# A change to a kernel

A Trainium2 kernel in raw Bass. Each change is traced through the code before it is run; then its result is given, and at the end why.

## The kernel

This version passes the check below. Parts that the changes do not touch are left out, as marked.

~~~python
import numpy as np
import concourse.bass as bass
from concourse import mybir
F32 = mybir.dt.float32
BF16 = mybir.dt.bfloat16
F16 = mybir.dt.float16
I32 = mybir.dt.int32
ALU = mybir.AluOpType
ACT = mybir.ActivationFunctionType
AX = mybir.AxisListType.X
P = 128
D = 128
J = 8
H = 2
JH = J // H
GE = P * J
W = 40
WW = 512
NT = 125
TC = 5
CN = NT * TC
QN = 8
QT = 4
QG = 4
HN = 50
CB = HN * QN
GW = QG * QN
DG = 10
HP = 10
NP_ = HN // HP
ROUND = 12582912.0
EPS = 1e-5
CH = (19, 8)
SQ = ((4, 15), (4,))
RT = ((6, 17), (6,))
def program(nc, x, src, dst, ea, eps, We, be, W1, b1, bn_g, bn_b, bn_rm, bn_rv, W2, b2, ln_g, ln_b,
            Wm, Wself, out):
    N = x.shape[0]
    E = src.shape[0]
    G = -(-E // GE)
    PAIRS = G // 2
    assert G == 2 * PAIRS and N % (2 * CN) == 0
    DUP = G * GE - E
    CPAIRS = N // (2 * CN)
    NW = -(-N // WW)
    NPAD = NW * WW
    assert NPAD >= N + W
    KT = E // P
    KREM = E - KT * P
    KC = -(-(KT + 1) // P)
    KPAD = KC * P
    KFULL = KT // P
    NQ = QG * G
    DC = 10
    assert HN * NT == N and DC * CN == N and DC * 2 * DG * GW >= N and NQ * QN >= N and KREM > 0
    x2_dram = nc.dram_tensor("x2_rows", (N, D), F32, kind="Internal").ap()
    counts = nc.dram_tensor("counts", (G, P, HN * GW), F16, kind="Internal").ap()
    from contextlib import ExitStack
    ctx = ExitStack()
    with ctx:
        def sb(name, shape, dt=F32):
            return ctx.enter_context(nc.sbuf_tensor(name, shape, dt))
        def ps(name, shape):
            return ctx.enter_context(nc.psum_tensor(name, shape, F32))
        def sem(name):
            return ctx.enter_context(nc.semaphore(name))
        acc = sb("acc", [P, NPAD])
        iota = sb("iota", [P, NPAD])
# ... lines 69 to 85 left out
        be3 = sb("be3", [3, D], BF16)
        ones3 = sb("ones3", [3, P], BF16)
        reg = sb("reg", [P, 5760])
        Rh = [reg[:, n * 800:(n + 1) * 800].bitcast(BF16).rearrange("p (t c) -> p t c", t=QT) for n in range(2)]
        cbuf = [reg[:, 1600 + b * 800:2400 + b * 800].bitcast(F16).rearrange("p (t n) -> p t n", t=HN)
                for b in range(2)]
        Lh = [reg[:, 3200 + n * 256:3456 + n * 256].bitcast(BF16).rearrange("p (t c) -> p t c", t=QT)
              for n in range(2)]
        ea_sb = [reg[:, 3712 + b * 1024:4736 + b * 1024].rearrange("p (j d) -> p j d", j=J) for b in range(2)]
        z = reg[0:NT, 0:2560].rearrange("p (s t d) -> p s t d", s=4, t=TC)
        rest = reg[0:NT, 2560:3840].rearrange("p (s t d) -> p s t d", s=2, t=TC)
        hT = reg[:, 3840:4465].rearrange("p (t n) -> p t n", t=TC)
        aT = reg[:, 4480:5105].rearrange("p (t n) -> p t n", t=TC)
        srci = [sb(f"srci{b}", [P, J], I32) for b in range(2)]
        dsti = [sb(f"dsti{b}", [P, J], I32) for b in range(2)]
        xg = [sb(f"xg{b}", [P, J, D]) for b in range(2)]
        mix = sb("mix", [P, 9600])
        parts = mix[0:NT, :].bitcast(BF16).rearrange("p (s t d) -> p s t d", s=3, t=HN)
        lo_all = mix[:, 0:KPAD]
        kk_all = mix[:, KPAD:2 * KPAD]
        bq_all = mix[:, 2 * KPAD:3 * KPAD]
        at = 3 * KPAD
        eaT = [mix[:, at + h * 512:at + h * 512 + 512].rearrange("p (j e) -> p j e", j=JH) for h in range(H)]
        at += 1024
        pre = [mix[:, at + h * 512:at + h * 512 + 512].rearrange("p (j e) -> p j e", j=JH) for h in range(H)]
        at += 1024
        msg = [mix[:, at + h * 512:at + h * 512 + 512].rearrange("p (j e) -> p j e", j=JH) for h in range(H)]
        assert at + 1024 <= 9600
        big = sb("big", [P, 12800])
        drow = big[:, 0:KPAD]
        srow = big[:, KPAD:2 * KPAD]
        drow_i, srow_i = drow.bitcast(I32), srow.bitcast(I32)
        drow_f = big[:, 2 * KPAD:3 * KPAD]
        srow_f = big[:, 3 * KPAD:4 * KPAD]
        iota8 = big[:, 4 * KPAD:4 * KPAD + NQ]
        below = big[:, 4 * KPAD + NQ:4 * KPAD + NQ + KC * NQ // 2].bitcast(BF16).rearrange("p (c q) -> p c q", c=KC)
        assert 4 * KPAD + NQ + KC * NQ // 2 <= 12800
        piece = [big[:, k * 1600:(k + 1) * 1600].bitcast(F16).rearrange("p (g t n) -> p g t n", g=DG, t=HP)
                 for k in range(NP_)]
        whot = big[:, 0:J * WW].rearrange("p (j w) -> p j w", j=J)
        ones_col = sb("ones_col", [P, 1], BF16)
        starts = sb("starts", [1, NQ], I32)
        starts_f = sb("starts_f", [1, NQ])
        tab = sb("tab", [P, CB], F16)
        tab0 = sb("tab0", [P, P], F16)
        key = [sb(f"key{n}", [P, 2, QT]) for n in range(2)]
        found = sb("found", [P, QT])
        fcol = sb("fcol", [P, 2])
        rel = sb("rel", [P, J])
        relm = sb("relm", [P, 2, J])
# ... lines 136 to 150 left out
        psC2 = ps("psC", [P, 8, D])
        psN = psC2
        psC = [psC2[:, 4 * n:4 * n + 4, :].rearrange("p a b -> p (a b)")[:, 0:CB] for n in range(2)]
        psS = [psM2[0:1, 4 * n:4 * n + 4, :].rearrange("p a b -> p (a b)")[:, 0:NQ // 2] for n in range(2)]
        s_const = sem("s_const")
        s_ioc = sem("s_ioc")
# ... lines 157 to 170 left out
        s_rel = sem("s_rel")
        s_hot = sem("s_hot")
        s_seg = sem("s_seg")
        s_acc = sem("s_acc")
# ... lines 175 to 194 left out
        e_nm = sem("e_nm")
        e_bl = sem("e_bl")
        e_cnt = sem("e_cnt")
        e_st = sem("e_st")
        c_key = sem("c_key")
        c_hot = sem("c_hot")
        c_mm = sem("c_mm")
# ... lines 202 to 219 left out
        s_through = sem("s_through")
        s_acc0 = sem("s_acc0")
# ... lines 222 to 227 left out
        block = ctx.enter_context(nc.Block())
        def later(value):
            return not isinstance(value, int) or value > 0
        def edges(t, off):
            return t[bass.ds(off, GE)].rearrange("(p j) -> p j", j=J)
        def attrs(off):
            return ea[bass.ds(off, GE), :].rearrange("(p j) d -> p (j d)", j=J)
        def group_offset(i, b, last):
            return E - GE if last and b == 1 else i * (2 * GE) + b * GE
        def node_rows(t, c):
            return t[bass.ds(c * CN, CN), :].rearrange("(t p) d -> p t d", p=NT)
        SMALL = 3 + 2 + 6 + 3 + 1
        @block.sync
        def _(sp):
            sp.wait_ge(e_clr, 2)
            cut = KFULL * P * P
            for rows_i, t in ((drow_i, dst), (srow_i, src)):
                sp.dma_start(rows_i[:, 0:KFULL * P].rearrange("p (c e) -> p c e", c=KFULL),
                             t[0:cut].rearrange("(c p e) -> p c e", p=P, e=P)).then_inc(e_row, 16)
                sp.dma_start(rows_i[0:KT - KFULL * P, KFULL * P:KPAD],
                             t[cut:KT * P].rearrange("(p e) -> p e", e=P)).then_inc(e_row, 16)
                sp.dma_start(rows_i[KT - KFULL * P:KT - KFULL * P + 1, KFULL * P:KFULL * P + KREM],
                             t[KT * P:E].rearrange("(o e) -> o e", o=1)).then_inc(e_row, 16)
            for k, w in enumerate((We, W1, W2)):
                sp.dma_start(wrow[:, k, :], w).then_inc(s_const, 16)
            sp.dma_start(Wm_sb[:, :], Wm).then_inc(s_const, 16)
            sp.dma_start(Ws_sb[:, :], Wself).then_inc(s_const, 16)
            for k, v in enumerate((b1, bn_g, bn_b, bn_rm, bn_rv)):
                sp.dma_start(cols[:, k:k + 1], v.rearrange("(p o) -> p o", o=1)).then_inc(s_const, 16)
            sp.dma_start(cols[:, 5:6], eps.rearrange("(a o) -> a o", o=1).broadcast_to([P, 1])).then_inc(s_const, 16)
            for k, v in enumerate((b2, ln_g, ln_b)):
                sp.dma_start(rows[:, k, :], v.rearrange("(o d) -> o d", o=1).broadcast_to([P, D])).then_inc(s_const, 16)
            sp.dma_start(be_row[:, 0, :], be.rearrange("(o d) -> o d", o=1)).then_inc(s_const, 16)
            sp.wait_ge(s_prep, 5)
            for k in range(3):
                sp.dma_start(be3[k:k + 1, :], be_part[0:1, k, :]).then_inc(s_be, 16)
            def load(i, b, last):
                off = group_offset(i, b, last)
                if later(16 * J * i):
                    sp.wait_ge(s_xg[b], 16 * J * i)
                sp.sem_inc(s_through, 1)
                if later(2 * i + b - 1):
                    sp.wait_ge(s_acc, 2 * i + b - 1)
                sp.dma_start(srci[b][:, :], edges(src, off)).then_inc(s_ix[b], 16)
                sp.dma_start(dsti[b][:, :], edges(dst, off)).then_inc(s_ea[b], 16)
                if later(H * i):
                    sp.wait_ge(s_tr[b], H * i)
                sp.dma_start(ea_sb[b][:, :, :].rearrange("p j d -> p (j d)"), attrs(off)).then_inc(s_ea[b], 16)
# ... lines 276 to 282 left out
            def general_loads(l, sp_off, g):
                if later(g * NW):
                    sp.wait_ge(g_acc[l], g * NW)
                sp.dma_start(srci[0][:, :], edges(src, sp_off)).then_inc(g_in[l], 16)
                sp.dma_start(dsti[0][:, :], edges(dst, sp_off)).then_inc(g_in[l], 16)
                if l == 0:
                    sp.dma_start(ea_sb[0][:, :, :].rearrange("p j d -> p (j d)"), attrs(sp_off)).then_inc(g_in[l], 16)
            def general(l):
                sp.wait_ge((s_flag, s_flag2)[l], 1)
                v = sp.value_load((flag, flag2)[l][0:1, 0:1], min_val=0, max_val=1)
                with sp.If(v == 1):
                    general_loads(l, 0, 0)
                    with sp.Fori(1, G - 1) as g:
                        general_loads(l, g * GE, g)
                    general_loads(l, E - GE, G - 1)
# ... lines 298 to 300 left out
                def step(i):
                    for b in range(2):
                        c = i * 2 + b
                        if later(16 * i):
                            sp.wait_ge(n_out[l][b], 16 * i)
                        sp.dma_start(xc[b][:, :, :], node_rows(source, c)).then_inc(n_x[l][b], 16)
                    for b in range(2):
                        c = i * 2 + b
                        sp.wait_ge(n_ch[l], c * CH[l] + CH[l])
                        sp.dma_start(node_rows(target, c), oc[b][:, :, :]).then_inc(n_out[l][b], 16)
# ... lines 311 to 318 left out
            def dense_loads(c):
                for h in range(2):
                    for k in range(NP_):
                        if later(c * (2 * NP_) + (h * NP_ + k - NP_ + 1)):
                            sp.wait_ge(p_us, c * (2 * NP_) + (h * NP_ + k - NP_ + 1))
                        sp.dma_start(piece[k][:, :, :, :],
                                     counts[bass.ds(c * (2 * DG) + h * DG, DG), :, k * HP * GW:(k + 1) * HP * GW]
                                     .rearrange("g p (t n) -> p g t n", t=HP)).then_inc(p_ld[k], 16)
# ... lines 327 to 333 left out
        def _(pool):
# ... lines 335 to 337 left out
            pool.memset(ones_col[:, :], 1.0).then_inc(s_ioc, 1)
            pool.wait_ge(s_ioc, 4)
            pool.affine_select(out=ident[:, :], in_=ident[:, :], compare_op=ALU.not_equal, fill=1.0, base=0,
                               pattern=[[-1, P]], channel_multiplier=1).then_inc(s_ioc, 1)
            pool.affine_select(out=keep[:, :], in_=keep[:, :], compare_op=ALU.is_ge, fill=0.0, base=-DUP,
                               pattern=[[1, J]], channel_multiplier=J).then_inc(s_ioc, 1)
            pool.iota(iota[:, :], [[1, NPAD]], base=0, channel_multiplier=0,
                      allow_small_or_imprecise_dtypes=True).then_inc(s_ioc, 1)
            pool.iota(iota8, [[QN, NQ]], base=0, channel_multiplier=0,
                      allow_small_or_imprecise_dtypes=True).then_inc(s_ioc, 1)
            pool.iota(tab[:, :], [[1, CB]], base=1, channel_multiplier=0,
                      allow_small_or_imprecise_dtypes=True).then_inc(s_ioc, 1)
            pool.iota(tab0[:, :], [[1, P]], base=0, channel_multiplier=0,
                      allow_small_or_imprecise_dtypes=True).then_inc(s_ioc, 1)
            def gather(table, idx, rows_, signal):
                pool.sem_inc(s_through, 1)
                for j in range(J):
                    pool.indirect_dma_start(rows_[:, j, :], None, table,
                                            bass.IndirectOffsetOnAxis(ap=idx[:, j:j + 1], axis=0)).then_inc(signal, 16)
            def group(i, b):
                pool.wait_ge(s_ix[b], 16 * i + 16)
                if later(H * i):
                    pool.wait_ge(s_pre[b], H * i)
                gather(x[:, :], srci[b], xg[b], s_xg[b])
# ... lines 362 to 366 left out
            def general(l, table):
                pool.wait_ge((s_flag, s_flag2)[l], 1)
                v = pool.value_load((flag, flag2)[l][0:1, 0:1], min_val=0, max_val=1)
                with pool.If(v == 1):
                    def group(g):
                        pool.wait_ge(g_in[l], g * (48 - 16 * l) + (48 - 16 * l))
                        if later(g * NW):
                            pool.wait_ge(g_acc[l], g * NW)
                        gather(table, srci[0], xg[0], g_xg[l])
                    group(0)
                    with pool.Fori(1, G) as g:
                        group(g)
# ... lines 379 to 402 left out
        def _(act):
            act.wait_ge(s_prep, 7)
            nc.scalar.activation(bn_t[:, 1:2], bn_t[:, 0:1], ACT.Sqrt).then_inc(s_bn, 1)
            for n_, (out_, ps_) in enumerate(((srow[:, 0:J * P], psT2[:, :, :]),
                                              (srow[:, J * P:KPAD], psC2[:, 0:KC - J, :]),
                                              (drow[:, 0:J * P], psM2[:, :, :]),
                                              (drow[:, J * P:KPAD], psT2[:, 0:KC - J, :]))):
                act.wait_ge(e_tr, n_ + 1)
                nc.scalar.copy(out_.rearrange("p (c e) -> p c e", e=P), ps_).then_inc(e_cp, 1)
            def group(i, b):
                g = i * 2 + b
                for h in range(H):
                    act.wait_ge(s_tr[b], H * i + h + 1)
                    if later(4 * i + 2 * b):
                        act.wait_ge(s_mm, 4 * i + 2 * b)
                    nc.scalar.copy(eaT[h][:, :, :], psT[h][:, :, :]).then_inc(s_eaT, 1)
                if later(16 * i):
                    act.wait_ge(c_st[b], 16 * i)
                for q in range(QG):
                    act.wait_ge(c_mm, g * QG + (q + 1))
                    nc.scalar.copy(cbuf[b][:, :, q * QN:(q + 1) * QN],
                                   psC[q % 2].rearrange("p (t n) -> p t n", t=HN)).then_inc(c_ev, 1)
                for h in range(H):
                    act.wait_ge(s_pre[b], H * i + h + 1)
                    if later(2 * i + b):
                        act.wait_ge(s_seg, 2 * i + b)
                    nc.scalar.activation(msg[h][:, :, :], pre[h][:, :, :], ACT.Relu).then_inc(s_msg, 1)
                act.wait_ge(c_ev, g * QG + QG)
                act.dma_start(counts[bass.ds(g, 1), :, :].rearrange("g p f -> (g p) f"),
                              cbuf[b][:, :, :].rearrange("p t n -> p (t n)")).then_inc(c_st[b], 16)
# ... lines 433 to 440 left out
                def general_group(g):
                    for h in range(H):
                        act.wait_ge(g_tr, g * H + (h + 1))
                        if later(g * H):
                            act.wait_ge(g_mm, g * H)
                        nc.scalar.copy(eaT[h][:, :, :], psT[h][:, :, :]).then_inc(g_eaT, 1)
                    for h in range(H):
                        act.wait_ge(g_pre, g * H + (h + 1))
                        if later(g * NW):
                            act.wait_ge(g_seg[0], g * NW)
                        nc.scalar.activation(msg[h][:, :, :], pre[h][:, :, :], ACT.Relu).then_inc(g_msg, 1)
# ... lines 452 to 454 left out
            def step(c):
                act.wait_ge(n_h1, c + 1)
                if later(c):
                    act.wait_ge(n_h2[0], c)
                nc.scalar.activation(aT[:, :, :], psT_node, ACT.Relu, bias=bn_bias[:, :],
                                     scale=bn_scale[:, :]).then_inc(n_a1, 1)
                for k in range(2):
                    act.wait_ge(n_ch[0], c * CH[0] + SQ[0][k])
                    nc.scalar.activation(z[:, 1, :, :], z[:, 0, :, :], ACT.Square).then_inc(n_sq[0], 1)
                    act.wait_ge(n_ch[0], c * CH[0] + RT[0][k])
                    nc.scalar.activation(st[:, 4, :], st[:, 3, :], ACT.Sqrt).then_inc(n_sq[0], 1)
# ... lines 466 to 468 left out
            def dense(c):
                for h in range(2):
                    act.wait_ge(p_us, c * (2 * NP_) + NP_ * (h + 1))
                    nc.scalar.copy(acc[:, bass.ds(c * (2 * DG * GW) + h * DG * GW, DG * GW)],
                                   psA[h][:, 0:DG * GW]).then_inc(p_ev, 1)
# ... lines 474 to 476 left out
            def step(c):
                act.wait_ge(n_xT[1], c + 1)
                if later(c):
                    act.wait_ge(n_h2[1], c)
                nc.scalar.copy(aT[:, :, :], psN_node).then_inc(n_aT, 1)
                act.wait_ge(n_ch[1], c * CH[1] + SQ[1][0])
                nc.scalar.activation(z[:, 1, :, :], z[:, 0, :, :], ACT.Square).then_inc(n_sq[1], 1)
                act.wait_ge(n_ch[1], c * CH[1] + RT[1][0])
                nc.scalar.activation(st[:, 4, :], st[:, 3, :], ACT.Sqrt).then_inc(n_sq[1], 1)
# ... lines 486 to 489 left out
        def _(dve):
            nc.vector.memset(drow_i, -1).then_inc(e_clr, 1)
            nc.vector.memset(srow_i, -1).then_inc(e_clr, 1)
            nc.vector.memset(acc[:, :], 0.0).then_inc(s_acc0, 1)
            nc.vector.memset(found[:, :], 0.0).then_inc(s_acc0, 1)
            nc.vector.memset(vmax[:, :], 0.0).then_inc(s_acc0, 1)
            nc.vector.memset(vmin[:, :], 0.0).then_inc(s_acc0, 1)
            dve.wait_ge(s_const, 16 * SMALL)
            n = [0]
            def prep(ins):
                n[0] += 1
                ins.then_inc(s_prep, 1)
                dve.wait_ge(s_prep, n[0])
# ... lines 503 to 513 left out
            prep(nc.vector.scalar_tensor_tensor(out=bn_bias[:, :], in0=bn_t[:, 3:4], scalar=bn_scale[:, :],
                                                in1=cols[:, 2:3], op0=ALU.mult, op1=ALU.add))
            dve.wait_ge(s_ioc, 10)
            prep(nc.vector.tensor_scalar(keep1[:, :], keep[:, :], -1.0, None, ALU.add))
            dve.wait_ge(s_wT, 1)
            for k, t in enumerate((WeT, W1T, W2T)):
                nc.vector.tensor_copy(t[:, :], psT[0][:, k, :]).then_inc(s_ready, 1)
            dve.wait_ge(s_acc0, 4)
            dve.wait_ge(e_row, 96)
            nc.vector.tensor_copy(srow_f, srow_i).then_inc(e_f, 1)
            nc.vector.tensor_copy(drow_f, drow_i).then_inc(e_f, 1)
            dve.wait_ge(e_f, 2)
            dve.wait_ge(s_ioc, 10)
            for c in range(KC):
                nc.vector.tensor_scalar(below[:, c, :], iota8, drow_f[:, c * P:c * P + 1], None,
                                        ALU.is_gt).then_inc(e_bl, 1)
            m = [0]
            def number(ins):
                m[0] += 1
                ins.then_inc(e_nm, 1)
                dve.wait_ge(e_nm, m[0])
            dve.wait_ge(e_cp, 2)
            number(nc.vector.tensor_scalar(lo_all, srow, 1.0 / NT, 0.5 / NT - 0.5, ALU.mult, ALU.add))
            number(nc.vector.tensor_scalar(kk_all, lo_all, ROUND, None, ALU.add))
            number(nc.vector.tensor_scalar(kk_all, kk_all, -ROUND, None, ALU.add))
            number(nc.vector.scalar_tensor_tensor(out=lo_all, in0=kk_all, scalar=-float(NT), in1=srow,
                                                  op0=ALU.mult, op1=ALU.add))
            dve.wait_ge(e_cp, 4)
            number(nc.vector.tensor_scalar(srow, drow, 1.0 / QN, 0.5 / QN - 0.5, ALU.mult, ALU.add))
            number(nc.vector.tensor_scalar(srow, srow, ROUND, None, ALU.add))
            number(nc.vector.tensor_scalar(bq_all, srow, -ROUND, None, ALU.add))
            number(nc.vector.scalar_tensor_tensor(out=drow, in0=bq_all, scalar=-float(QN), in1=drow,
                                                  op0=ALU.mult, op1=ALU.add))
            number(nc.vector.scalar_tensor_tensor(out=kk_all, in0=kk_all, scalar=float(QN), in1=drow,
                                                  op0=ALU.mult, op1=ALU.add))
            number(nc.vector.tensor_scalar(kk_all, kk_all, 1.0, None, ALU.add))
            dve.wait_ge(e_cnt, 1)
            for n_ in range(2):
                nc.vector.tensor_scalar(starts_f[:, n_ * (NQ // 2):(n_ + 1) * (NQ // 2)], psS[n_],
                                        -float(KPAD - KT), 0.0, ALU.add, ALU.max).then_inc(e_st, 1)
            dve.wait_ge(e_st, 2)
            nc.vector.tensor_scalar(starts[:, :], starts_f[:, :], float(KT + 1 - QT), None,
                                    ALU.min).then_inc(e_st, 1)
            dve.wait_ge(e_st, 3)
            def block(g, q):
                n_ = q % 2
                dve.sem_inc(s_through, 1)
                first = dve.value_load(starts[0:1, bass.ds(g * QG + q, 1)], min_val=0, max_val=KT + 1 - QT)
                if later(g * QG + (q - 1)):
                    dve.wait_ge(c_mm, g * QG + (q - 1))
                    dve.wait_ge(c_hot, g * QG + (q - 1))
                nc.vector.tensor_copy(key[n_][:, 0, :], lo_all[:, bass.ds(first, QT)]).then_inc(c_key, 1)
                nc.vector.scalar_tensor_tensor(out=key[n_][:, 1, :], in0=bq_all[:, bass.ds(first, QT)],
                                               scalar=iota[:, bass.ds(g * QG + q, 1)],
                                               in1=kk_all[:, bass.ds(first, QT)],
                                               op0=ALU.is_equal, op1=ALU.mult).then_inc(c_key, 1)
                dve.wait_ge(c_key, g * (3 * QG) + (3 * q + 2))
                nc.vector.scalar_tensor_tensor(out=found[:, :], in0=key[n_][:, 1, :], scalar=1.0, in1=found[:, :],
                                               op0=ALU.min, op1=ALU.add).then_inc(c_key, 1)
                for t in range(QT):
                    nc.vector.tensor_scalar(Lh[n_][:, t, :], tab0[:, :], key[n_][:, 0, t:t + 1], None, ALU.is_equal)
                    ins = nc.vector.tensor_scalar(Rh[n_][:, t, :], tab[:, :], key[n_][:, 1, t:t + 1], None,
                                                  ALU.is_equal)
                ins.then_inc(c_hot, 1)
                dve.wait_ge(c_key, g * (3 * QG) + (3 * q + 3))
            hot_in1 = iota[:, 0:W].unsqueeze(1).broadcast_to([P, J, W])
            def base_of(idx):
                dve.sem_inc(s_through, 1)
                return dve.value_load(idx[0:1, 0:1], min_val=0, max_val=N - 1)
            def masked(where, signal):
                nc.vector.tensor_mul(relm[:, 0, :], where, keep[:, :]).then_inc(signal, 1)
                dve.wait_ge(signal, 1)
                nc.vector.tensor_add(relm[:, 1, :], relm[:, 0, :], keep1[:, :]).then_inc(signal, 1)
                dve.wait_ge(signal, 2)
                return relm[:, 1, :]
            def add(g, b):
                base = base_of(dsti[b])
                dve.wait_ge(s_seg, g + 1)
                if later(g):
                    dve.wait_ge(s_acc, g)
                nc.vector.tensor_add(acc[:, bass.ds(base, W)], acc[:, bass.ds(base, W)],
                                     psA[0][:, 0:W]).then_inc(s_acc, 1)
            def group(i, b, last):
                g = i * 2 + b
                dve.wait_ge(s_ea[b], 32 * i + 32)
                base = base_of(dsti[b])
                if later(g):
                    dve.wait_ge(s_hot, g)
                nc.vector.tensor_scalar(rel[:, :], dsti[b][:, :], iota[:, bass.ds(base, 1)], None,
                                        ALU.subtract).then_inc(s_rel, 1)
                dve.wait_ge(s_rel, g * 3 + 1)
                nc.vector.tensor_tensor(vmax[:, :], vmax[:, :], rel[:, :], ALU.max).then_inc(s_rel, 1)
                nc.vector.tensor_tensor(vmin[:, :], vmin[:, :], rel[:, :], ALU.min).then_inc(s_rel, 1)
                dve.wait_ge(s_rel, g * 3 + 3)
                for q in range(QG):
                    block(g, q)
                    if q == 1:
                        if later(g):
                            add(g - 1, 1 - b)
                        where = masked(rel[:, :], s_mask) if last and b == 1 else rel[:, :]
                        nc.vector.tensor_tensor(hot[:, :, :], where.unsqueeze(2).broadcast_to([P, J, W]), hot_in1,
                                                ALU.is_equal).then_inc(s_hot, 1)
                dve.wait_ge(s_xg[b], 16 * J * i + 16 * J)
                if later(2 * g):
                    dve.wait_ge(s_msg, 2 * g)
                for h in range(H):
                    dve.wait_ge(s_mm, g * 2 + (h + 1))
                    nc.vector.tensor_add(pre[h][:, :, :], psM[h][:, :, :],
                                         xg[b][:, h * JH:(h + 1) * JH, :]).then_inc(s_pre[b], 1)
# ... lines 623 to 626 left out
                    group(i, b, False)
            for b in range(2):
                group(PAIRS - 1, b, True)
            add(G - 1, 1)
            k = [0]
            def chk(ins):
                k[0] += 1
                ins.then_inc(s_chk, 1)
                dve.wait_ge(s_chk, k[0])
# ... lines 636 to 670 left out
            def general(l):
                dve.wait_ge((s_flag, s_flag2)[l], 1)
                v = dve.value_load((flag, flag2)[l][0:1, 0:1], min_val=0, max_val=1)
                with dve.If(v == 1):
                    nc.vector.memset(acc[:, :], 0.0).then_inc(g_z[l], 1)
                    dve.wait_ge(g_z[l], 1)
                    general_group(l, 0, False)
                    with dve.Fori(1, G - 1) as g:
                        general_group(l, g, False)
                    general_group(l, G - 1, True)
                    dve.wait_ge(g_acc[l], G * NW)
# ... lines 682 to 686 left out
            def chain(l, c):
                k = [0]
                def link(ins):
                    k[0] += 1
                    ins.then_inc(n_ch[l], 1)
                    dve.wait_ge(n_ch[l], c * CH[l] + k[0])
                    return k[0]
                return link
            def per_row(col):
                return st[:, col, :].unsqueeze(2).broadcast_to([NT, TC, D])
# ... lines 697 to 708 left out
            def param(k):
                return rows[0:NT, k, :].unsqueeze(1).broadcast_to([NT, TC, D])
# ... lines 711 to 760 left out
        def _(pe):
# ... lines 762 to 773 left out
                    ins = nc.tensor.transpose(out_[:, c - c0, :], in_[:, c * P:(c + 1) * P], ident[:, :])
                ins.then_inc(e_tr, 1)
            pe.wait_ge(e_cp, 3)
            pe.wait_ge(e_bl, KC)
            for c in range(KC):
                for n_ in range(2):
                    ins = nc.tensor.matmul(psS[n_], ones_col[:, :], below[:, c, n_ * (NQ // 2):(n_ + 1) * (NQ // 2)],
                                           start=c == 0, stop=c == KC - 1)
            ins.then_inc(e_cnt, 1)
            pe.wait_ge(e_cp, 4)
            pe.wait_ge(e_st, 2)
            pe.wait_ge(s_be, 48)
            def block(g, q):
                pe.wait_ge(c_hot, g * QG + (q + 1))
                if later(g * QG + (q - 1)):
                    pe.wait_ge(c_ev, g * QG + (q - 1))
                for t in range(QT):
                    ins = nc.tensor.matmul(psC[q % 2], Lh[q % 2][:, t, :], Rh[q % 2][:, t, :], start=t == 0,
                                           stop=t == QT - 1)
                ins.then_inc(c_mm, 1)
            def transpose_group(b, signal):
                for h in range(H):
                    for j in range(JH):
                        ins = nc.tensor.transpose(psT[h][:, j, :], ea_sb[b][:, h * JH + j, :], ident[:, :])
                    ins.then_inc(signal, 1)
            def project(h, signal):
                nc.tensor.matmul(psM[h][:, :, :], ones3[:, :], be3[:, :].unsqueeze(1).broadcast_to([3, JH, D]),
                                 start=True, stop=False)
                for j in range(JH):
                    ins = nc.tensor.matmul(psM[h][:, j, :], eaT[h][:, j, :], WeT[:, :], start=False,
                                           stop=j == JH - 1)
                ins.then_inc(signal, 1)
            def group(i, b):
                g = i * 2 + b
                pe.wait_ge(s_ea[b], 32 * i + 32)
                if later(2 * g):
                    pe.wait_ge(s_eaT, 2 * g)
                transpose_group(b, s_tr[b])
                block(g, 0)
                if later(H * (i + b)):
                    pe.wait_ge(s_pre[1 - b], H * (i + b))
                for h in range(H):
                    pe.wait_ge(s_eaT, g * 2 + (h + 1))
                    project(h, s_mm)
                for q in range(1, QG):
                    block(g, q)
                pe.wait_ge(s_hot, g + 1)
                if later(g):
                    pe.wait_ge(s_acc, g)
                for h in range(H):
                    pe.wait_ge(s_msg, g * 2 + (h + 1))
                    for j in range(JH):
                        ins = nc.tensor.matmul(psA[0][:, 0:W], msg[h][:, j, :], hot[:, h * JH + j, :],
                                               start=h + j == 0, stop=h * JH + j == J - 1)
                ins.then_inc(s_seg, 1)
# ... lines 829 to 840 left out
                    def group(g):
                        if l == 0:
                            pe.wait_ge(g_in[l], g * 48 + 48)
                            if later(g * H):
                                pe.wait_ge(g_eaT, g * H)
                            transpose_group(0, g_tr)
                            if later(g * H):
                                pe.wait_ge(g_pre, g * H)
                            for h in range(H):
                                pe.wait_ge(g_eaT, g * H + (h + 1))
                                project(h, g_mm)
                            pe.wait_ge(g_msg, g * H + H)
                        else:
                            pe.wait_ge(g_xg[l], g * (16 * J) + 16 * J)
                        pe.sem_inc(s_through, 1)
                        with pe.Fori(0, NW) as w:
                            pe.wait_ge(g_hot[l], g * NW + w + 1)
                            for j in range(J):
                                rows_ = msg[j // JH][:, j % JH, :] if l == 0 else xg[0][:, j, :]
                                ins = nc.tensor.matmul(psA[0][:, :], rows_, whot[:, j, :], start=j == 0,
                                                       stop=j == J - 1)
                            ins.then_inc(g_seg[l], 1)
# ... lines 863 to 928 left out
_INS = ["x", "src", "dst", "edge_attr_128", "L0_gnn_eps", "L0_gnn_We", "L0_gnn_be", "L0_gnn_W1", "L0_gnn_b1",
        "L0_gnn_bn_g", "L0_gnn_bn_b", "L0_gnn_bn_rm", "L0_gnn_bn_rv", "L0_gnn_W2", "L0_gnn_b2", "L0_gnn_ln_g",
        "L0_gnn_ln_b", "L1_gnn_W", "L1_gnn_W_self"]
def kernel(**inputs):
# ... lines 933 to 936 left out
    for name in _INS:
# ... lines 938 to 941 left out
        args.append(nc.dram_tensor(f"in_{name}", a.shape, mybir.dt.from_np(a.dtype), kind="ExternalInput").ap())
    n = inputs["x"].shape[0]
    out = nc.dram_tensor("out_rows", (n, D), F32, kind="ExternalOutput").ap()
# ... lines 945 to 948 left out
~~~

## The check

Each version is built for the chip and then run in the instruction-level simulator with its race detector on. The run must end, and the outputs must be finite and agree with the reference within bounds. A version can fail by a data race, a semaphore race, a deadlock, NaN or inf, wrong values, a read of memory that it has not written, or a refusal by the build. The simulator fills memory that was never written with NaN and refuses most reads of bytes that still belong to an earlier tile.

## Change 1, to the kernel above

~~~diff
--- before.py
+++ after.py
@@ -20,7 +20,8 @@
 TC = 5
 CN = NT * TC
 QN = 8
-QT = 4
+QT = 3
+SH = 4
 QG = 4
 HN = 50
 CB = HN * QN
@@ -51,6 +52,11 @@
     KPAD = KC * P
     KFULL = KT // P
     NQ = QG * G
+    PLANE = 3 * KPAD
+    SE = P // SH
+    UPAD = SH * KPAD - (-(-E // SE))
+    UMAX = SH * (KT + 1 - QT) + SH - 1
+    SLOTS = 9
     DC = 10
     assert HN * NT == N and DC * CN == N and DC * 2 * DG * GW >= N and NQ * QN >= N and KREM > 0
     x2_dram = nc.dram_tensor("x2_rows", (N, D), F32, kind="Internal").ap()
@@ -86,14 +92,16 @@
         be3 = sb("be3", [3, D], BF16)
         ones3 = sb("ones3", [3, P], BF16)
         reg = sb("reg", [P, 5760])
-        Rh = [reg[:, n * 800:(n + 1) * 800].bitcast(BF16).rearrange("p (t c) -> p t c", t=QT) for n in range(2)]
+        Rh = [reg[:, n * 800:n * 800 + QT * CB // 2].bitcast(BF16).rearrange("p (t c) -> p t c", t=QT)
+              for n in range(2)]
         cbuf = [reg[:, 1600 + b * 800:2400 + b * 800].bitcast(F16).rearrange("p (t n) -> p t n", t=HN)
                 for b in range(2)]
-        Lh = [reg[:, 3200 + n * 256:3456 + n * 256].bitcast(BF16).rearrange("p (t c) -> p t c", t=QT)
+        Lh = [reg[:, 3200 + n * 256:3200 + n * 256 + QT * P // 2].bitcast(BF16).rearrange("p (c t) -> p c t", t=QT)
               for n in range(2)]
         ea_sb = [reg[:, 3712 + b * 1024:4736 + b * 1024].rearrange("p (j d) -> p j d", j=J) for b in range(2)]
         z = reg[0:NT, 0:2560].rearrange("p (s t d) -> p s t d", s=4, t=TC)
         rest = reg[0:NT, 2560:3840].rearrange("p (s t d) -> p s t d", s=2, t=TC)
+        below = [reg[:, n * NQ // 2:(n + 1) * NQ // 2].bitcast(BF16) for n in range(SLOTS)]
         hT = reg[:, 3840:4465].rearrange("p (t n) -> p t n", t=TC)
         aT = reg[:, 4480:5105].rearrange("p (t n) -> p t n", t=TC)
         srci = [sb(f"srci{b}", [P, J], I32) for b in range(2)]
@@ -101,9 +109,8 @@
         xg = [sb(f"xg{b}", [P, J, D]) for b in range(2)]
         mix = sb("mix", [P, 9600])
         parts = mix[0:NT, :].bitcast(BF16).rearrange("p (s t d) -> p s t d", s=3, t=HN)
-        lo_all = mix[:, 0:KPAD]
-        kk_all = mix[:, KPAD:2 * KPAD]
-        bq_all = mix[:, 2 * KPAD:3 * KPAD]
+        lo_f = mix[:, 0:KPAD]
+        kk_f = mix[:, KPAD:2 * KPAD]
         at = 3 * KPAD
         eaT = [mix[:, at + h * 512:at + h * 512 + 512].rearrange("p (j e) -> p j e", j=JH) for h in range(H)]
         at += 1024
@@ -112,24 +119,25 @@
         msg = [mix[:, at + h * 512:at + h * 512 + 512].rearrange("p (j e) -> p j e", j=JH) for h in range(H)]
         assert at + 1024 <= 9600
         big = sb("big", [P, 12800])
-        drow = big[:, 0:KPAD]
-        srow = big[:, KPAD:2 * KPAD]
+        num = big[:, 0:SH * PLANE // 2].bitcast(F16)
+        drow, srow, drow_f, srow_f = (acc[:, k * KPAD:(k + 1) * KPAD] for k in range(4))
         drow_i, srow_i = drow.bitcast(I32), srow.bitcast(I32)
-        drow_f = big[:, 2 * KPAD:3 * KPAD]
-        srow_f = big[:, 3 * KPAD:4 * KPAD]
-        iota8 = big[:, 4 * KPAD:4 * KPAD + NQ]
-        below = big[:, 4 * KPAD + NQ:4 * KPAD + NQ + KC * NQ // 2].bitcast(BF16).rearrange("p (c q) -> p c q", c=KC)
-        assert 4 * KPAD + NQ + KC * NQ // 2 <= 12800
+        assert 4 * KPAD <= NPAD and SH * PLANE // 2 <= 12800
         piece = [big[:, k * 1600:(k + 1) * 1600].bitcast(F16).rearrange("p (g t n) -> p g t n", g=DG, t=HP)
                  for k in range(NP_)]
         whot = big[:, 0:J * WW].rearrange("p (j w) -> p j w", j=J)
         ones_col = sb("ones_col", [P, 1], BF16)
+        iota16 = sb("iota16", [P, NQ], F16)
+        fb = sb("fb", [P, KC * SH])
         starts = sb("starts", [1, NQ], I32)
-        starts_f = sb("starts_f", [1, NQ])
+        starts_f = mix[0:1, 2 * KPAD:2 * KPAD + NQ]
+        starts_k = mix[0:1, 2 * KPAD + NQ:2 * KPAD + 2 * NQ]
+        starts_s = lo_f[0:1, 0:NQ]
+        bases = sb("bases", [1, G], I32)
         tab = sb("tab", [P, CB], F16)
-        tab0 = sb("tab0", [P, P], F16)
-        key = [sb(f"key{n}", [P, 2, QT]) for n in range(2)]
-        found = sb("found", [P, QT])
+        tab0 = sb("tab0", [P, P, QT], F16)
+        key = [sb(f"key{n}", [P, QG * QT]) for n in range(2)]
+        found = sb("found", [P, QG * QT])
         fcol = sb("fcol", [P, 2])
         rel = sb("rel", [P, J])
         relm = sb("relm", [P, 2, J])
@@ -195,6 +203,8 @@
         e_nm = sem("e_nm")
         e_bl = sem("e_bl")
         e_cnt = sem("e_cnt")
+        e_rot = sem("e_rot")
+        e_bs = sem("e_bs")
         e_st = sem("e_st")
         c_key = sem("c_key")
         c_hot = sem("c_hot")
@@ -248,6 +258,10 @@
                              t[cut:KT * P].rearrange("(p e) -> p e", e=P)).then_inc(e_row, 16)
                 sp.dma_start(rows_i[KT - KFULL * P:KT - KFULL * P + 1, KFULL * P:KFULL * P + KREM],
                              t[KT * P:E].rearrange("(o e) -> o e", o=1)).then_inc(e_row, 16)
+            sp.dma_start(bases[0:1, 0:G - 1].unsqueeze(2),
+                         dst[0:(G - 1) * GE].rearrange("(o g e) -> o g e", o=1, e=GE)[:, :, 0:1],
+                         allow_slow_non_contiguous=True).then_inc(e_bs, 16)
+            sp.dma_start(bases[0:1, G - 1:G], dst[E - GE:E - GE + 1].rearrange("(o e) -> o e", o=1)).then_inc(e_bs, 16)
             for k, w in enumerate((We, W1, W2)):
                 sp.dma_start(wrow[:, k, :], w).then_inc(s_const, 16)
             sp.dma_start(Wm_sb[:, :], Wm).then_inc(s_const, 16)
@@ -265,10 +279,9 @@
                 off = group_offset(i, b, last)
                 if later(16 * J * i):
                     sp.wait_ge(s_xg[b], 16 * J * i)
-                sp.sem_inc(s_through, 1)
-                if later(2 * i + b - 1):
-                    sp.wait_ge(s_acc, 2 * i + b - 1)
                 sp.dma_start(srci[b][:, :], edges(src, off)).then_inc(s_ix[b], 16)
+                if later(6 * i + 3 * b - 3):
+                    sp.wait_ge(s_rel, 6 * i + (3 * b - 3))
                 sp.dma_start(dsti[b][:, :], edges(dst, off)).then_inc(s_ea[b], 16)
                 if later(H * i):
                     sp.wait_ge(s_tr[b], H * i)
@@ -343,11 +356,11 @@
                                pattern=[[1, J]], channel_multiplier=J).then_inc(s_ioc, 1)
             pool.iota(iota[:, :], [[1, NPAD]], base=0, channel_multiplier=0,
                       allow_small_or_imprecise_dtypes=True).then_inc(s_ioc, 1)
-            pool.iota(iota8, [[QN, NQ]], base=0, channel_multiplier=0,
+            pool.iota(iota16[:, :], [[1, NQ]], base=0, channel_multiplier=0,
                       allow_small_or_imprecise_dtypes=True).then_inc(s_ioc, 1)
             pool.iota(tab[:, :], [[1, CB]], base=1, channel_multiplier=0,
                       allow_small_or_imprecise_dtypes=True).then_inc(s_ioc, 1)
-            pool.iota(tab0[:, :], [[1, P]], base=0, channel_multiplier=0,
+            pool.iota(tab0[:, :, :], [[1, P], [0, QT]], base=0, channel_multiplier=0,
                       allow_small_or_imprecise_dtypes=True).then_inc(s_ioc, 1)
             def gather(table, idx, rows_, signal):
                 pool.sem_inc(s_through, 1)
@@ -409,6 +422,12 @@
                                               (drow[:, J * P:KPAD], psT2[:, 0:KC - J, :]))):
                 act.wait_ge(e_tr, n_ + 1)
                 nc.scalar.copy(out_.rearrange("p (c e) -> p c e", e=P), ps_).then_inc(e_cp, 1)
+            act.wait_ge(e_nm, 14)
+            for sh in range(1, SH):
+                k = sh * SE
+                act.dma_start(num[0:P - k, sh * PLANE:(sh + 1) * PLANE], num[k:P, 0:PLANE]).then_inc(e_rot, 16)
+                act.dma_start(num[P - k:P, sh * PLANE:(sh + 1) * PLANE].rearrange("p (a k) -> p a k", a=3)[:, :, 0:KPAD - 1],
+                              num[0:k, 0:PLANE].rearrange("p (a k) -> p a k", a=3)[:, :, 1:KPAD]).then_inc(e_rot, 16)
             def group(i, b):
                 g = i * 2 + b
                 for h in range(H):
@@ -490,7 +509,6 @@
         def _(dve):
             nc.vector.memset(drow_i, -1).then_inc(e_clr, 1)
             nc.vector.memset(srow_i, -1).then_inc(e_clr, 1)
-            nc.vector.memset(acc[:, :], 0.0).then_inc(s_acc0, 1)
             nc.vector.memset(found[:, :], 0.0).then_inc(s_acc0, 1)
             nc.vector.memset(vmax[:, :], 0.0).then_inc(s_acc0, 1)
             nc.vector.memset(vmin[:, :], 0.0).then_inc(s_acc0, 1)
@@ -518,76 +536,101 @@
             dve.wait_ge(s_wT, 1)
             for k, t in enumerate((WeT, W1T, W2T)):
                 nc.vector.tensor_copy(t[:, :], psT[0][:, k, :]).then_inc(s_ready, 1)
-            dve.wait_ge(s_acc0, 4)
             dve.wait_ge(e_row, 96)
             nc.vector.tensor_copy(srow_f, srow_i).then_inc(e_f, 1)
             nc.vector.tensor_copy(drow_f, drow_i).then_inc(e_f, 1)
             dve.wait_ge(e_f, 2)
-            dve.wait_ge(s_ioc, 10)
-            for c in range(KC):
-                nc.vector.tensor_scalar(below[:, c, :], iota8, drow_f[:, c * P:c * P + 1], None,
-                                        ALU.is_gt).then_inc(e_bl, 1)
             m = [0]
             def number(ins):
                 m[0] += 1
                 ins.then_inc(e_nm, 1)
                 dve.wait_ge(e_nm, m[0])
+            number(nc.vector.tensor_scalar(fb[:, :], drow_f.rearrange("p (u e) -> p u e", e=SE)[:, :, 0],
+                                           1.0 / QN, 0.5 / QN - 0.5, ALU.mult, ALU.add))
+            number(nc.vector.tensor_scalar(fb[:, :], fb[:, :], ROUND, None, ALU.add))
+            number(nc.vector.tensor_scalar(fb[:, :], fb[:, :], -ROUND, None, ALU.add))
+            dve.wait_ge(s_ioc, 10)
+            for n_ in range(KC * SH):
+                if n_ >= SLOTS:
+                    dve.wait_ge(e_cnt, n_ - SLOTS + 1)
+                nc.vector.tensor_scalar(below[n_ % SLOTS], iota16[:, :], fb[:, n_:n_ + 1], None,
+                                        ALU.is_gt).then_inc(e_bl, 1)
+            numv = num[:, 0:PLANE]
             dve.wait_ge(e_cp, 2)
-            number(nc.vector.tensor_scalar(lo_all, srow, 1.0 / NT, 0.5 / NT - 0.5, ALU.mult, ALU.add))
-            number(nc.vector.tensor_scalar(kk_all, lo_all, ROUND, None, ALU.add))
-            number(nc.vector.tensor_scalar(kk_all, kk_all, -ROUND, None, ALU.add))
-            number(nc.vector.scalar_tensor_tensor(out=lo_all, in0=kk_all, scalar=-float(NT), in1=srow,
+            number(nc.vector.tensor_scalar(lo_f, srow, 1.0 / NT, 0.5 / NT - 0.5, ALU.mult, ALU.add))
+            number(nc.vector.tensor_scalar(kk_f, lo_f, ROUND, None, ALU.add))
+            number(nc.vector.tensor_scalar(kk_f, kk_f, -ROUND, None, ALU.add))
+            number(nc.vector.scalar_tensor_tensor(out=numv[:, 0:KPAD], in0=kk_f, scalar=-float(NT), in1=srow,
                                                   op0=ALU.mult, op1=ALU.add))
             dve.wait_ge(e_cp, 4)
             number(nc.vector.tensor_scalar(srow, drow, 1.0 / QN, 0.5 / QN - 0.5, ALU.mult, ALU.add))
             number(nc.vector.tensor_scalar(srow, srow, ROUND, None, ALU.add))
-            number(nc.vector.tensor_scalar(bq_all, srow, -ROUND, None, ALU.add))
-            number(nc.vector.scalar_tensor_tensor(out=drow, in0=bq_all, scalar=-float(QN), in1=drow,
+            number(nc.vector.tensor_scalar(srow, srow, -ROUND, None, ALU.add))
+            number(nc.vector.tensor_copy(numv[:, 2 * KPAD:3 * KPAD], srow))
+            number(nc.vector.scalar_tensor_tensor(out=drow, in0=srow, scalar=-float(QN), in1=drow,
                                                   op0=ALU.mult, op1=ALU.add))
-            number(nc.vector.scalar_tensor_tensor(out=kk_all, in0=kk_all, scalar=float(QN), in1=drow,
+            number(nc.vector.scalar_tensor_tensor(out=kk_f, in0=kk_f, scalar=float(QN), in1=drow,
                                                   op0=ALU.mult, op1=ALU.add))
-            number(nc.vector.tensor_scalar(kk_all, kk_all, 1.0, None, ALU.add))
-            dve.wait_ge(e_cnt, 1)
+            number(nc.vector.tensor_scalar(numv[:, KPAD:2 * KPAD], kk_f, 1.0, None, ALU.add))
+            nc.vector.memset(acc[:, :], 0.0).then_inc(s_acc0, 1)
+            dve.wait_ge(e_cnt, KC * SH)
             for n_ in range(2):
                 nc.vector.tensor_scalar(starts_f[:, n_ * (NQ // 2):(n_ + 1) * (NQ // 2)], psS[n_],
-                                        -float(KPAD - KT), 0.0, ALU.add, ALU.max).then_inc(e_st, 1)
+                                        -float(UPAD + 1), 0.0, ALU.add, ALU.max).then_inc(e_st, 1)
             dve.wait_ge(e_st, 2)
-            nc.vector.tensor_scalar(starts[:, :], starts_f[:, :], float(KT + 1 - QT), None,
-                                    ALU.min).then_inc(e_st, 1)
-            dve.wait_ge(e_st, 3)
-            def block(g, q):
+            w_ = [2]
+            def start(ins):
+                w_[0] += 1
+                ins.then_inc(e_st, 1)
+                dve.wait_ge(e_st, w_[0])
+            start(nc.vector.tensor_scalar(starts_f, starts_f, float(UMAX), None, ALU.min))
+            start(nc.vector.tensor_scalar(starts_k, starts_f, 1.0 / SH, 0.5 / SH - 0.5, ALU.mult, ALU.add))
+            start(nc.vector.tensor_scalar(starts_k, starts_k, ROUND, None, ALU.add))
+            start(nc.vector.tensor_scalar(starts_k, starts_k, -ROUND, None, ALU.add))
+            start(nc.vector.scalar_tensor_tensor(out=starts_s, in0=starts_k, scalar=-float(SH), in1=starts_f,
+                                                 op0=ALU.mult, op1=ALU.add))
+            start(nc.vector.scalar_tensor_tensor(out=starts[:, :], in0=starts_s, scalar=float(PLANE), in1=starts_k,
+                                                 op0=ALU.mult, op1=ALU.add))
+            dve.wait_ge(e_rot, 16 * 2 * (SH - 1))
+            dve.wait_ge(e_bs, 32)
+            dve.wait_ge(s_acc0, 4)
+            def keys(g, b):
+                dve.sem_inc(s_through, 1)
+                first = [dve.value_load(starts[0:1, bass.ds(g * QG + q, 1)], min_val=0,
+                                        max_val=(SH - 1) * PLANE + KT + 1 - QT) for q in range(QG)]
+                for q in range(QG):
+                    ins = nc.vector.scalar_tensor_tensor(
+                        out=key[b][:, q * QT:(q + 1) * QT], in0=num[:, bass.ds(first[q] + 2 * KPAD, QT)],
+                        scalar=iota[:, bass.ds(g * QG + q, 1)], in1=num[:, bass.ds(first[q] + KPAD, QT)],
+                        op0=ALU.is_equal, op1=ALU.mult)
+                ins.then_inc(c_key, 1)
+                dve.wait_ge(c_key, g * 2 + 1)
+                nc.vector.scalar_tensor_tensor(out=found[:, :], in0=key[b][:, :], scalar=1.0, in1=found[:, :],
+                                               op0=ALU.min, op1=ALU.add).then_inc(c_key, 1)
+                return first
+            def block(g, b, q, first):
                 n_ = q % 2
-                dve.sem_inc(s_through, 1)
-                first = dve.value_load(starts[0:1, bass.ds(g * QG + q, 1)], min_val=0, max_val=KT + 1 - QT)
                 if later(g * QG + (q - 1)):
                     dve.wait_ge(c_mm, g * QG + (q - 1))
-                    dve.wait_ge(c_hot, g * QG + (q - 1))
-                nc.vector.tensor_copy(key[n_][:, 0, :], lo_all[:, bass.ds(first, QT)]).then_inc(c_key, 1)
-                nc.vector.scalar_tensor_tensor(out=key[n_][:, 1, :], in0=bq_all[:, bass.ds(first, QT)],
-                                               scalar=iota[:, bass.ds(g * QG + q, 1)],
-                                               in1=kk_all[:, bass.ds(first, QT)],
-                                               op0=ALU.is_equal, op1=ALU.mult).then_inc(c_key, 1)
-                dve.wait_ge(c_key, g * (3 * QG) + (3 * q + 2))
-                nc.vector.scalar_tensor_tensor(out=found[:, :], in0=key[n_][:, 1, :], scalar=1.0, in1=found[:, :],
-                                               op0=ALU.min, op1=ALU.add).then_inc(c_key, 1)
+                nc.vector.tensor_tensor(Lh[n_], tab0[:, :, :],
+                                        num[:, bass.ds(first[q], QT)].unsqueeze(1).broadcast_to([P, P, QT]),
+                                        ALU.is_equal)
                 for t in range(QT):
-                    nc.vector.tensor_scalar(Lh[n_][:, t, :], tab0[:, :], key[n_][:, 0, t:t + 1], None, ALU.is_equal)
-                    ins = nc.vector.tensor_scalar(Rh[n_][:, t, :], tab[:, :], key[n_][:, 1, t:t + 1], None,
-                                                  ALU.is_equal)
+                    ins = nc.vector.tensor_scalar(Rh[n_][:, t, :], tab[:, :], key[b][:, q * QT + t:q * QT + t + 1],
+                                                  None, ALU.is_equal)
                 ins.then_inc(c_hot, 1)
-                dve.wait_ge(c_key, g * (3 * QG) + (3 * q + 3))
             hot_in1 = iota[:, 0:W].unsqueeze(1).broadcast_to([P, J, W])
-            def base_of(idx):
+            def base_of(g):
                 dve.sem_inc(s_through, 1)
-                return dve.value_load(idx[0:1, 0:1], min_val=0, max_val=N - 1)
+                return dve.value_load(bases[0:1, bass.ds(g, 1)], min_val=0, max_val=N - 1)
             def masked(where, signal):
                 nc.vector.tensor_mul(relm[:, 0, :], where, keep[:, :]).then_inc(signal, 1)
                 dve.wait_ge(signal, 1)
                 nc.vector.tensor_add(relm[:, 1, :], relm[:, 0, :], keep1[:, :]).then_inc(signal, 1)
                 dve.wait_ge(signal, 2)
                 return relm[:, 1, :]
-            def add(g, b):
-                base = base_of(dsti[b])
+            def add(g):
+                base = base_of(g)
                 dve.wait_ge(s_seg, g + 1)
                 if later(g):
                     dve.wait_ge(s_acc, g)
@@ -596,7 +639,7 @@
             def group(i, b, last):
                 g = i * 2 + b
                 dve.wait_ge(s_ea[b], 32 * i + 32)
-                base = base_of(dsti[b])
+                base = base_of(g)
                 if later(g):
                     dve.wait_ge(s_hot, g)
                 nc.vector.tensor_scalar(rel[:, :], dsti[b][:, :], iota[:, bass.ds(base, 1)], None,
@@ -605,11 +648,12 @@
                 nc.vector.tensor_tensor(vmax[:, :], vmax[:, :], rel[:, :], ALU.max).then_inc(s_rel, 1)
                 nc.vector.tensor_tensor(vmin[:, :], vmin[:, :], rel[:, :], ALU.min).then_inc(s_rel, 1)
                 dve.wait_ge(s_rel, g * 3 + 3)
+                first = keys(g, b)
                 for q in range(QG):
-                    block(g, q)
+                    block(g, b, q, first)
                     if q == 1:
                         if later(g):
-                            add(g - 1, 1 - b)
+                            add(g - 1)
                         where = masked(rel[:, :], s_mask) if last and b == 1 else rel[:, :]
                         nc.vector.tensor_tensor(hot[:, :, :], where.unsqueeze(2).broadcast_to([P, J, W]), hot_in1,
                                                 ALU.is_equal).then_inc(s_hot, 1)
@@ -627,7 +671,7 @@
                     group(i, b, False)
             for b in range(2):
                 group(PAIRS - 1, b, True)
-            add(G - 1, 1)
+            add(G - 1)
             k = [0]
             def chk(ins):
                 k[0] += 1
@@ -774,12 +818,12 @@
                     ins = nc.tensor.transpose(out_[:, c - c0, :], in_[:, c * P:(c + 1) * P], ident[:, :])
                 ins.then_inc(e_tr, 1)
             pe.wait_ge(e_cp, 3)
-            pe.wait_ge(e_bl, KC)
-            for c in range(KC):
+            for c in range(KC * SH):
+                pe.wait_ge(e_bl, c + 1)
                 for n_ in range(2):
-                    ins = nc.tensor.matmul(psS[n_], ones_col[:, :], below[:, c, n_ * (NQ // 2):(n_ + 1) * (NQ // 2)],
-                                           start=c == 0, stop=c == KC - 1)
-            ins.then_inc(e_cnt, 1)
+                    ins = nc.tensor.matmul(psS[n_], ones_col[:, :], below[c % SLOTS][:, n_ * (NQ // 2):(n_ + 1) * (NQ // 2)],
+                                           start=c == 0, stop=c == KC * SH - 1)
+                ins.then_inc(e_cnt, 1)
             pe.wait_ge(e_cp, 4)
             pe.wait_ge(e_st, 2)
             pe.wait_ge(s_be, 48)
@@ -788,7 +832,7 @@
                 if later(g * QG + (q - 1)):
                     pe.wait_ge(c_ev, g * QG + (q - 1))
                 for t in range(QT):
-                    ins = nc.tensor.matmul(psC[q % 2], Lh[q % 2][:, t, :], Rh[q % 2][:, t, :], start=t == 0,
+                    ins = nc.tensor.matmul(psC[q % 2], Lh[q % 2][:, :, t], Rh[q % 2][:, t, :], start=t == 0,
                                            stop=t == QT - 1)
                 ins.then_inc(c_mm, 1)
             def transpose_group(b, signal):
~~~

### Trace

1. Hunks in order.
- Constants: QT 4→3; new SH, PLANE, SE, UPAD, UMAX, SLOTS.
- `reg` views: smaller Rh and Lh, Lh becomes (c t), nine `below` slots.
- `mix`: `lo_f`, `kk_f`. `big`: f16 `num`. The row buffers move into `acc`.
- New `iota16`, `fb`, `bases`; `starts_f/k/s` move into `mix`; `tab0`, `key`, `found` reshaped; semaphores e_rot, e_bs.
- SP: two `bases` loads; in `load` the s_acc wait goes and an s_rel wait guards dsti.
- Pool: new iota16 and tab0 patterns. ACT: six rotation DMAs.
- DVE: later acc memset, `fb`, slotted `below`, new numbering and starts, `keys`, `block`, `base_of`.
- PE: 52 count steps, stride-3 weights.

2. Sizes. `HN * NT == N` gives N = 6250 and NPAD = 13*512 = 6656. `4 * KPAD <= NPAD` needs KPAD ≤ 1664, or KC ≤ 13. E is not printed; E = 200000 is taken as an example: KT 1562, KREM 64, KC 13, KPAD 1664, G 196, NQ 784. Then 4*1664 = 6656 exactly, PLANE = 4992, and num takes 9984 of 12800 words. In bytes per partition, iota16 adds 1568, fb 208, bases 784, tab0 512, key 32, found 32; starts_f removes 3136. Net growth is about zero.

3. Does anything else use acc while it holds rows? DVE clears two rows (e_clr 2), SP fills them (e_row 96), DVE copies to the `_f` rows, PE transposes, ACT writes back (e_cp 4). `memset(acc)` follows `wait_ge(e_cp, 4)` and the waited fourteenth `number`. The fourth ACT copy waits for e_tr 4, so all transposes have finished reading. `s_acc0` totals 3+1 = 4, waited before `keys`. Closed.

4. `below` slots: 9*392 = 3528 words. Does that touch ea_sb, which SP may load early? ea_sb starts at 3712, so no. Rh and Lh are overlapped, but DVE writes those after `wait_ge(e_cnt, KC * SH)`, and cbuf is written after c_mm. Slot run: n=9 waits e_cnt 1 (matmuls of 0 done); n=30 waits 22 (matmuls of 21 done); n=51 waits 43 (matmuls of 42 done, same slot 6). PE waits e_bl c+1. Could it deadlock? PE needs e_cp 3, which needs transposes after e_f 2, already incremented before the loop. ACT has not yet met `wait_ge(e_nm, 14)`. No cycle. Part of PE's transpose loop is left out.

5. Numbers. `fb` = round((d+0.5)/8 − 0.5) = floor(d/8); for −1 it gives −1. `iota16 > fb` equals 8q > d. The view [P, 52, 32] at e=0 yields quarter-chunk starts. Padding quarters always count; UPAD = 6656−6250 = 406. At q=0: 406−407 = −1, clamped to 0. Otherwise the result is the last quarter starting before node 8q, capped at UMAX. All are exact in fp32; iota16, bq ≤ 781 and key ≤ 400 are exact in f16. psS holds 392 fp32, inside one bank.

6. starts_f and starts_k take 2*784 = 1568 of the 1664 words at 2*KPAD, ending before eaT; starts_s reuses lo_f after its last waited read. Each `start` waits on its own count, 3 to 8. PE's `wait_ge(e_st, 2)` still marks both psS reads. Closed.

7. e_nm count: 3 for fb, 4 for src, 3 for srow, copy, drow, kk_f, final = 14. ACT waits exactly 14, so plane 0 is complete. The rotation maps num_s[p,k] to edge 128k+32s+p: the first DMA copies partitions 32s.., the second takes column k+1 on the tail. Is column KPAD−1 of the tails, never written, read? The largest column is KT+1−QT+2 = 1562 < 1663. No. That column 1562 in plane 3 takes 1563, padding of −1, which matches no q. Destinations are disjoint. DVE waits e_rot 96, the full sum; an intermediate sum never serves as a wait, so the Trainium skill's DMA semaphore warning is respected.

8. Is the window wide enough? It is 384 edges, with up to 32 before the block, leaving 352 for 8 nodes. The mean at 32 per node is 256; with spread near 16 this is six spreads away. A miss leaves `found` short and would set the flag for the general path, if the left-out check is as before.

9. Keys. key[b] at g is written over reads in g−2. Block (g−1,3) waits c_mm 4(g−1)+2; PE had waited c_hot for block (g−1,1), later on DVE than every g−2 read. Ordered. `c_key` at g waits 2g+1, which includes found of g−1 (count 2g), so found's read-after-write closes. In the last group found has no direct wait, yet block q=2 waits c_mm, behind c_hot of block 0, issued after found on the strict FIFO engine. Lh and Rh: block m waits c_mm m−1, so block m−2 has been consumed; m=2 waits 1, m=783 waits 782.

10. Operands. `tensor_tensor` writes Lh [128,128,3] from tab0 and a broadcast num, both starting at partition 0, so the quadrant hang warning is not met. Rh uses 600 of 800 words, Lh 192 of 256. PE reads `Lh[:, :, t]`, step 3, 128 columns, matching the writer's (c t). num bound: 3*4992+1560+3328+3 = 19867 < 19968.

11. dsti reuse: load for g waits s_rel 3(g−1); at g=2 it is 3, at g=3 it is 6, at g=195 it is 582: exactly group g−2 finished. Do other readers remain? `add` now takes `bases`, so no. Is srci safe without s_acc? `wait_ge(s_xg[b], 16 * J * i)` covers finished gathers. s_ea: DVE had seen 32i+32 before s_rel rose, so the next dsti increment starts only after both previous ones; PE's older wait is already met. The later ea load still waits s_tr.

12. `bases`: entries g*GE for g<195 and E−GE for 195, the same offsets as `group_offset`. e_bs 32 is waited before any `base_of`.

13. big is now live through the group loop. Can `piece` or `whot` overwrite num early? whot is used under the flag after the loop. SP's pieces come after layer-0 node rows, which depend on the finished acc, hence on c_hot of all blocks. The surrounding dense and nodes lines are left out, but the shown order gives this chain. Closed as far as printed.

14. Weighing: the riskiest new access is DVE reading `num` in `keys` and `block`, closed by `wait_ge(e_rot, 16 * 2 * (SH - 1))` together with the 1562 < 1663 bound. Residual risks are register use for four live starts, the window width and the left-out dense order. No fault follows from the printed lines, so the forecast is a pass.

Verdict before the run: it passes the check (chance of passing: 82 in 100).

### Result

The version passed the check.

## Why change 1 passed

A near version failed with a data race:

~~~text
RaceCondition: Single-core race (core 0)
WRITE(reg) without proper synchronization with prior op WRITE(reg) that updates s_ea0 to 32, but this WRITE only waited on s_ea0 >= 0. The prior op is SDMA packets on HWDGE queue of SP (qSPDynamicHW) engines 0,1,2,3,4,5,6,7,8,9,10,11,12,13,14,15 (#28 on engine 0).
Prior Instruction I-82 :  SP DMACopy out=[dt.float32@reg_set+3712:[[5760, 128], [1, 1024]]] in=[dt.float32@in_edge_attr_128_set:[[1024, 128], [1, 1024]]] queue=qSPDynamicHW mode=Copy oob_is_err=True cce_op=AluOpType.bypass single_packet=False ant_dge_precooked=True  update:S[s_ea0]+=16
[cut]
~~~

From that version to this one:

~~~diff
--- before.py
+++ after.py
@@ -57,5 +57,5 @@
     UPAD = SH * KPAD - (-(-E // SE))
     UMAX = SH * (KT + 1 - QT) + SH - 1
-    SLOTS = 14
+    SLOTS = 9
     DC = 10
     assert HN * NT == N and DC * CN == N and DC * 2 * DG * GW >= N and NQ * QN >= N and KREM > 0
~~~

The change moves `below` out of `big` into `reg`, where `ea_sb[0]` starts at word 3712. For group 0, `if later(H * i)` gives no `s_tr` wait, so SP may load attributes while DVE still writes count slots. Nothing orders the two. What keeps them apart is space: `SLOTS = 9`.

The printed asserts bound this. `NQ * QN >= N` with N = 6250 and even G gives NQ ≥ 784, so a slot is at least 392 words. Ten slots reach at least 3920, past 3712. Nine take 3528 words at NQ = 784 and stay below 3712 up to NQ = 824. G itself is not printed.

With `SLOTS = 14` the slots end at 5488 or later, over all of `ea_sb[0]` and into `ea_sb[1]`. The message names the prior op: the SP copy to `reg_set+3712`, 1024 words, updating `s_ea0` to 32. The second write is cut. It is likely the DVE `below[n_ % SLOTS]` write, which waits on no `s_ea`. `SLOTS` is the only differing line.

Slot reuse is held by `dve.wait_ge(e_cnt, n_ - SLOTS + 1)`. In the earlier kernel `below` lay in `big`, apart from `ea_sb`. The deciding rule, that a DMA's write and an engine's write to the same bytes need an ordering wait, comes from the message; the layout comes from the code.

On a chip. No chip run of this version is shown, and a pass in the simulator leaves that open.

The trace in hindsight. The forecast was right. Step 4 decided it: it set 9*392 = 3528 against 3712, named SP's early load, and ran slot reuse at n = 9, 30 and 51. Steps 2 and 4 to 12 use numbers from the guessed E = 200000 and G = 196; the `dense_loads` index reaches 200 groups if c runs to DC-1, and that loop bound is left out, so G may be larger. At G = 200, nine slots take 3600 words and still fit. Steps 4, 8 and 13 also lean on left-out transpose, check, dense and node lines. The pass settles, for the simulator and these inputs, the doubts on register use and dense order. It does not by itself show that the window is wide enough, since by step 8 a miss may be caught by the general path.

To carry over. When a rotating scratch buffer moves into memory shared with a load that has no first-trip wait, multiply slot count by slot size and compare with the start of that load's buffer, besides checking the slot-reuse wait.
